# A change to a kernel

A Trainium2 kernel in Tile for eight cores. Each change is traced through the code before it is run; then its result is given, and at the end why.

## The inputs

From the reference program:

~~~python
kernel_name = 'mk_prb_d1_jaxref_r4_2d08ed'
~~~

The reference program's inputs, by name, type and shape, before any split over the cores:

~~~text
L0_attn_x: bfloat16 [4, 1024, 256]
L0_attn_conv_w: bfloat16 [256, 1, 4]
L0_attn_conv_b: bfloat16 [256]
L0_attn_Wd: bfloat16 [256, 256]
L0_attn_bd: bfloat16 [256]
L0_attn_Wb: bfloat16 [16, 256]
L0_attn_Wc: bfloat16 [16, 256]
L0_attn_log_a: bfloat16 [256, 16]
L0_attn_Wg: bfloat16 [256, 256]
L0_attn_bg: bfloat16 [256]
L0_attn_Wo: bfloat16 [256, 256]
L0_attn_bo: bfloat16 [256]
L0_ffn_kernel: bfloat16 [256, 256]
L0_ffn_bias: bfloat16 [256]
L0_ffn_a: bfloat16 [256, 16]
L0_ffn_b: bfloat16 [16, 256]
~~~

## The kernel

This version passes the check below.

~~~python
import numpy as np
import ml_dtypes
from concourse import bass, mybir
from concourse.libnrt import (
    PhysicalAddress,
    get_dma_mask_from_physical,
    logical_to_physical_core_id,
)
F32 = mybir.dt.float32
BF16 = mybir.dt.bfloat16
ACT = mybir.ActivationFunctionType
ALU = mybir.AluOpType
AX = mybir.AxisListType
P = 128
D = 256
N = 16
T = 1024
CH = 256
NCH = T // CH
G = 16
GB = 4
TPC = CH // P
GT = G // GB
W = CH + 2
MAGIC = 12582912.0
def input_shard_spec():
    half = ("hbm",)
    return {
        "L0_attn_x": (("core_a", "core_b"), None, None),
        "L0_attn_Wd": ("hbm", None),
        "L0_attn_bd": ("hbm",),
        "L0_attn_log_a": ("hbm", None),
        "L0_attn_Wg": ("hbm", None),
        "L0_attn_bg": ("hbm",),
    }
def _mask(src_phys, dst_phys, count, taken):
    free = get_dma_mask_from_physical(src_phys, dst_phys) & ~taken
    mine = [e for e in range(16) if free >> e & 1][:count]
    assert len(mine) == count
    return sum(1 << e for e in mine)
def _arm_info(arm):
    slot = arm.node_id_4
    lg = arm.logical
    chip = lg - lg % 8
    phys = [logical_to_physical_core_id(chip + r, slot, trn_type="TRN2") for r in range(8)]
    return lg % 8, phys
def _send(nc, cc, arm, targets, sem, src_of, dst_of, count=None):
    me, phys = _arm_info(arm)
    taken = 0
    transfers = []
    per = count or 16 // len(targets(me))
    order = sorted(targets(me), key=lambda r: get_dma_mask_from_physical(phys[me], phys[r]).bit_count())
    for r in order:
        m = _mask(phys[me], phys[r], per, taken)
        taken |= m
        pa = PhysicalAddress.from_phys(phys[r], node_id=arm.node_id_4)
        transfers.append(
            bass.RemoteDMATransfer(
                dma_engine_mask=m,
                srcs=[src_of(me, r)],
                dsts=[bass.Dst(dst_of(me, r), rid=pa.rid, pnc=pa.pnc, write_sem=sem.sem)],
                alu_op=bass.HOSTGEN_ALU_COPY,
            )
        )
    cc.remote_dma_fused(transfers)
def kernel(tc, ins, outs):
    import contextlib
    nc = tc.nc
    x = ins["L0_attn_x"]
    out = outs[0]
    pool_eng = mybir.EngineType.Pool
    E = mybir.EngineType
    eye_np = np.eye(P, dtype=ml_dtypes.bfloat16)
    ef_np = np.zeros((P, G * P + 248), dtype=ml_dtypes.bfloat16)
    for j in range(G * P):
        ef_np[j // N, j] = 1
    for k in range(P):
        ef_np[k, G * P + 120 + k // N] = 1
    eye_d = nc.inline_tensor(eye_np, name="eye_c")
    ef_d = nc.inline_tensor(ef_np, name="ef_c")
    with contextlib.ExitStack() as st:
        const = st.enter_context(tc.tile_pool(name="const", bufs=1))
        ps = st.enter_context(tc.tile_pool(name="ps", bufs=4, space=bass.MemoryType.PSUM))
        ps_y = st.enter_context(tc.tile_pool(name="psy", bufs=2, space=bass.MemoryType.PSUM))
        ps_o = st.enter_context(tc.tile_pool(name="pso", bufs=2, space=bass.MemoryType.PSUM))
        def ctile(shape, dtype, name):
            return const.tile(shape, dtype, name=name)
        zbuf = ctile([P, NCH, 2, P], BF16, "zbuf")
        gbuf = ctile([P, NCH, 8, D], BF16, "gbuf")
        nc.gpsimd.memset(gbuf[:].rearrange("p a b c -> p (a b c)").bitcast(F32), 0.0)
        cc = st.enter_context(
            tc.collective(replica_groups=[list(range(8))], shared_outs=[zbuf[:], gbuf[:]], sems=2 * NCH)
        )
        st.enter_context(tc.manual_schedule(engines={E.Activation, E.DVE, E.Pool, E.PE, E.SP}))
        nc.scalar.preload_act_table_set("natural_log_exp_and_others")
        xs = ctile([P, T // P, D], BF16, "xs")
        xv = x[0].rearrange("(j p) d -> p j d", p=P)
        nc.sync.dma_start(out=xs[:, 0:2, :], in_=xv[:, 0:2, :])
        ident = ctile([P, P], BF16, "ident")
        nc.scalar.dma_start(out=ident[:], in_=eye_d[:, :])
        cw = ctile([P, 2, 4], BF16, "cw")
        nc.scalar.dma_start(out=cw[:], in_=ins["L0_attn_conv_w"].rearrange("(h p) o k -> p h (o k)", p=P))
        nc.sync.dma_start(out=xs[:, 2:5, :], in_=xv[:, 2:5, :])
        nc.sync.dma_start(out=xs[:, 5:8, :], in_=xv[:, 5:8, :])
        cbt = ctile([P, 2], BF16, "cbt")
        nc.scalar.dma_start(out=cbt[:], in_=ins["L0_attn_conv_b"].rearrange("(h p) -> p h", p=P))
        wd = ctile([P, D], BF16, "wd")
        nc.sync.dma_start(out=wd[:], in_=ins["L0_attn_Wd"][:, :])
        wbc = ctile([2 * N, D], BF16, "wbc")
        nc.scalar.dma_start(out=wbc[0:N, :], in_=ins["L0_attn_Wb"][:, :])
        nc.sync.dma_start(out=wbc[N : 2 * N, :], in_=ins["L0_attn_Wc"][:, :])
        kern = ctile([P, 2, D], BF16, "kern")
        nc.gpsimd.dma_start(out=kern[:], in_=ins["L0_ffn_kernel"].rearrange("(h p) f -> p h f", p=P))
        bdg = ctile([P, 2], BF16, "bdg")
        nc.gpsimd.dma_start(out=bdg[:, 0:1], in_=ins["L0_attn_bd"].rearrange("(p o) -> p o", o=1))
        nc.gpsimd.dma_start(out=bdg[:, 1:2], in_=ins["L0_attn_bg"].rearrange("(p o) -> p o", o=1))
        la = ctile([G, P], BF16, "la")
        nc.sync.dma_start(out=la[:], in_=ins["L0_attn_log_a"].rearrange("(g e) n -> g (e n)", g=G))
        ef = ctile([P, G * P + 248], BF16, "ef")
        nc.sync.dma_start(out=ef[:], in_=ef_d[:, :])
        wg = ctile([P, D], BF16, "wg")
        nc.sync.dma_start(out=wg[:], in_=ins["L0_attn_Wg"][:, :])
        wo = ctile([P, 2, D], BF16, "wo")
        nc.sync.dma_start(out=wo[:], in_=ins["L0_attn_Wo"].rearrange("(h p) f -> p h f", p=P))
        fa = ctile([P, 2, N], BF16, "fa")
        nc.sync.dma_start(out=fa[:], in_=ins["L0_ffn_a"].rearrange("(h p) r -> p h r", p=P))
        fb = ctile([N, D], BF16, "fb")
        nc.sync.dma_start(out=fb[:], in_=ins["L0_ffn_b"][:, :])
        brow = ctile([2, 2, D], BF16, "brow")
        nc.sync.dma_start(
            out=brow[0:1], in_=ins["L0_ffn_bias"].rearrange("(o d) -> o d", o=1).unsqueeze(1).to_broadcast([1, 2, D])
        )
        nc.sync.dma_start(
            out=brow[1:2], in_=ins["L0_attn_bo"].rearrange("(o d) -> o d", o=1).unsqueeze(1).to_broadcast([1, 2, D])
        )
        par_s = nc.sync.partition_id() % 2
        par_v = nc.vector.partition_id() % 2
        par_p = nc.gpsimd.partition_id() % 2
        xres = ctile([P, NCH, D], BF16, "xres")
        xr4 = x[0].rearrange("(c q p) d -> q p c d", c=NCH, q=2)
        nc.sync.dma_start(out=xres[:], in_=xr4[bass.ds(par_s, 1)].squeeze(0))
        epst = ctile([P, 1], F32, "epst")
        nc.vector.memset(epst[:], 1e-5)
        xnT = ctile([P, 2, T + 4], BF16, "xnT")
        nc.vector.memset(xnT[:, :, 0:4], 0.0)
        ones2 = ctile([2, P], BF16, "ones2")
        nc.vector.memset(ones2[:], 1.0)
        ones1 = ctile([1, P], BF16, "ones1")
        nc.vector.memset(ones1[:], 1.0)
        NB = 8
        das, bts, hts, hcs = [], [], [], []
        for k in range(NB):
            da = ctile([P, GB, W], BF16, f"da{k}")
            nc.gpsimd.memset(da[:, :, 0:2], 0.0)
            das.append(da)
            bt = ctile([P, GB, W], BF16, f"bt{k}")
            nc.gpsimd.memset(bt[:, :, 0:2], 0.0)
            bts.append(bt)
        for k in range(4):
            hts.append(ctile([P, GB, W], BF16, f"ht{k}"))
            hcs.append(ctile([P, GB, CH], BF16, f"hc{k}"))
        urs = [ctile([P, GB, CH], BF16, f"ur{k}") for k in range(NCH * GT)]
        stats = ctile([P, T // P, 6], F32, "stats")
        mv = ctile([P, T // P, 2], F32, "mv")
        rstd = ctile([P, T // P], F32, "rstd")
        xn = ctile([P, T // P, D], BF16, "xn")
        def ln_stats(j):
            nc.vector.bn_stats(stats[:, j, :], xs[:, j, :])
            nc.vector.bn_aggr(mv[:, j, :], stats[:, j, :])
        def ln_rstd(j0, j1):
            nc.scalar.activation(rstd[:, j0:j1], mv[:, j0:j1, 1], ACT.Ln, bias=epst[:, 0:1])
            nc.scalar.activation(rstd[:, j0:j1], rstd[:, j0:j1], ACT.Exp, scale=-0.5)
        def ln_apply(j):
            nc.vector.tensor_scalar(
                xn[:, j, :], xs[:, j, :], mv[:, j, 0:1], rstd[:, j : j + 1], ALU.subtract, ALU.mult
            )
        def ptile():
            return ps.tile([P, 1024], BF16, name="pt", tag="ps")
        def pf32(name):
            return ps.tile([P, 512], F32, name=name, tag="ps")
        def xn_transpose(j0, j1, h, pt, o):
            for k, j in enumerate(range(j0, j1)):
                nc.tensor.transpose(pt[:, o + k * P : o + (k + 1) * P], xn[:, j, h * P : (h + 1) * P], ident[:])
        for j in (0, 1):
            ln_stats(j)
        ln_rstd(0, 2)
        cwd = ctile([P, 2, 4, P], BF16, "cwd")
        cwf = ctile([P, 2, 4], F32, "cwf")
        nc.gpsimd.tensor_copy(cwf[:], cw[:])
        for h in range(2):
            for k in range(4):
                nc.gpsimd.tensor_scalar(cwd[:, h, k, :], ident[:], cwf[:, h, k : k + 1], None, ALU.mult)
        cb = ctile([P, 2], F32, "cb")
        nc.gpsimd.tensor_copy(cb[:], cbt[:])
        bd = ctile([P, 2], F32, "bd")
        nc.gpsimd.tensor_copy(bd[:], bdg[:])
        nc.gpsimd.tensor_scalar(bd[:, 1:2], bd[:, 1:2], 0.5, None, ALU.mult)
        ln_stats(2)
        for j in (0, 1):
            ln_apply(j)
        pt = ptile()
        for h in range(2):
            xn_transpose(0, 2, h, pt, h * CH)
        nc.scalar.copy(xnT[:, 1, 4 : 4 + CH], pt[:, CH : 2 * CH])
        nc.vector.tensor_copy(xnT[:, 0, 4 : 4 + CH], pt[:, 0:CH])
        xc = ctile([P, 2, T], BF16, "xc")
        def conv(h, c0, c1, pc):
            for k in range(4):
                nc.tensor.matmul(
                    pc, cwd[:, h, k, :], xnT[:, h, 1 + k + c0 : 1 + k + c1], start=(k == 0), stop=(k == 3)
                )
        for j in range(3, 8):
            ln_stats(j)
        ln_rstd(2, 8)
        for h in range(2):
            pc = pf32("pc")
            conv(h, 0, CH, pc[:, 0:CH])
            nc.scalar.activation(xc[:, h, 0:CH], pc[:, 0:CH], ACT.Silu, bias=cb[:, h : h + 1])
        wT = ctile([P, 2, 2, P], BF16, "wT")
        wbcT = ctile([P, 2, 2, 8, N], BF16, "wbcT")
        pt = ptile()
        for h in range(2):
            nc.tensor.transpose(pt[:, h * P : (h + 1) * P], wd[:, h * P : (h + 1) * P], ident[:])
        for h in range(2):
            nc.tensor.transpose(pt[:, 256 + h * 32 : 288 + h * 32], wbc[:, h * P : (h + 1) * P], ident[0:32, 0:32])
        nc.vector.tensor_copy(wT[:, 0].rearrange("p b c -> p (b c)"), pt[:, 0 : 2 * P])
        for i in range(2):
            for h in range(2):
                nc.vector.tensor_copy(
                    wbcT[:, i, h],
                    pt[:, 256 + h * 32 + i * N : 256 + h * 32 + (i + 1) * N].unsqueeze(1).to_broadcast([P, 8, N]),
                )
        dt = ctile([P, T], BF16, "dt")
        u = ctile([P, T], BF16, "u")
        brep = ctile([P, T], BF16, "brep")
        crep = ctile([P, T], BF16, "crep")
        def delta(c0, c1):
            pd = pf32("pd")
            for h in range(2):
                nc.tensor.matmul(pd[:, 0 : c1 - c0], wT[:, 0, h, :], xc[:, h, c0:c1], start=(h == 0), stop=(h == 1))
            nc.scalar.activation(dt[:, c0:c1], pd[:, 0 : c1 - c0], ACT.Softplus, bias=bd[:, 0:1])
        def umul(c0, c1):
            nc.vector.tensor_tensor(
                u[:, c0:c1], dt[:, c0:c1], xc[:, bass.ds(par_v, 1), c0:c1].squeeze(1), ALU.mult
            )
        def proj(i, c0, c1, copy):
            pb = pf32("pb")
            for h in range(2):
                nc.tensor.matmul(
                    pb[:, 0 : c1 - c0], wbcT[:, i, h].rearrange("p a b -> p (a b)"), xc[:, h, c0:c1],
                    start=(h == 0), stop=(h == 1),
                )
            copy((brep, crep)[i][:, c0:c1], pb[:, 0 : c1 - c0])
        def spread(i):
            c, gb = divmod(i, GT)
            for k in range(GB):
                g = gb * GB + k
                nc.sync.dma_start(
                    out=urs[i][:, k, :],
                    in_=u[8 * g : 8 * g + 8, c * CH : (c + 1) * CH].unsqueeze(1).to_broadcast([8, N, CH]),
                )
        delta(0, CH)
        proj(0, 0, CH, nc.vector.tensor_copy)
        umul(0, CH)
        for i in range(GT):
            spread(i)
        proj(1, 0, CH, nc.vector.tensor_copy)
        for j in range(2, 8):
            ln_apply(j)
        for h in range(2):
            pt = ptile()
            xn_transpose(2, 8, h, pt, 0)
            nc.vector.tensor_copy(xnT[:, h, 4 + CH : 4 + T], pt[:, 0 : T - CH])
        pt = ptile()
        nc.tensor.transpose(pt[:, 0:G], la[:], ident[0:G, 0:G])
        acol = ctile([P, G], F32, "acol")
        nc.scalar.activation(acol[:], pt[:, 0:G], ACT.Exp)
        nc.vector.tensor_scalar(acol[:], acol[:], -1.0, None, ALU.mult)
        def decay(i):
            c, gb = divmod(i, GT)
            da = das[i % NB]
            for k2 in range(GB // 2):
                pdr = pf32("pdr")
                for k in range(2):
                    g = gb * GB + 2 * k2 + k
                    nc.tensor.matmul(
                        pdr[:, k * CH : (k + 1) * CH], ef[:, g * P : (g + 1) * P], dt[:, c * CH : (c + 1) * CH],
                        start=True, stop=True,
                    )
                for k in range(2):
                    g = gb * GB + 2 * k2 + k
                    nc.scalar.activation(
                        da[:, 2 * k2 + k, 2:W], pdr[:, k * CH : (k + 1) * CH], ACT.Exp, scale=acol[:, g : g + 1]
                    )
        def bmul(i, eng):
            sl = slice(i // GT * CH, (i // GT + 1) * CH)
            eng.tensor_tensor(
                bts[i % NB][:, :, 2:W], urs[i][:], brep[:, sl].unsqueeze(1).to_broadcast([P, GB, CH]), ALU.mult
            )
        def scan(i):
            ht = hts[i % 4]
            nc.vector.tensor_tensor_scan(
                ht[:].rearrange("p g t -> p (g t)"), das[i % NB][:].rearrange("p g t -> p (g t)"),
                bts[i % NB][:].rearrange("p g t -> p (g t)"), 0.0, ALU.mult, ALU.add,
            )
            if i + GT < NCH * GT:
                nc.vector.tensor_copy(bts[(i + GT) % NB][:, :, 1], ht[:, :, W - 1])
        def cmul(i, eng):
            sl = slice(i // GT * CH, (i // GT + 1) * CH)
            eng.tensor_tensor(
                hcs[i % 4][:], hts[i % 4][:, :, 2:W], crep[:, sl].unsqueeze(1).to_broadcast([P, GB, CH]), ALU.mult
            )
        pys = {}
        def reduce(i):
            c, gb = divmod(i, GT)
            if gb == 0:
                pys[c] = ps_y.tile([P, CH], F32, name="py", tag="py")
            for k in range(GB):
                g = gb * GB + k
                nc.tensor.matmul(
                    pys[c][:], ef[:, G * P + 120 - 8 * g : G * P + 248 - 8 * g], hcs[i % 4][:, k, :],
                    start=(g == 0), stop=(g == G - 1),
                )
        for i in range(2):
            decay(i)
        pcs = []
        for h in range(2):
            pc = ps_o.tile([P, 512], F32, name="pcb", tag="po")
            conv(h, CH, 3 * CH, pc[:])
            pcs.append(pc)
        for i in range(2, GT):
            decay(i)
        bmul(0, nc.vector)
        scan(0)
        cmul(0, nc.gpsimd)
        bmul(1, nc.vector)
        scan(1)
        cmul(1, nc.gpsimd)
        for h in range(2):
            nc.scalar.activation(xc[:, h, CH : 3 * CH], pcs[h][:], ACT.Silu, bias=cb[:, h : h + 1])
        pc = pf32("pc")
        for h in range(2):
            conv(h, 3 * CH, T, pc[:, h * CH : (h + 1) * CH])
            nc.scalar.activation(xc[:, h, 3 * CH : T], pc[:, h * CH : (h + 1) * CH], ACT.Silu, bias=cb[:, h : h + 1])
        delta(CH, 3 * CH)
        delta(3 * CH, T)
        reduce(0)
        bmul(2, nc.vector)
        scan(2)
        cmul(2, nc.gpsimd)
        bmul(3, nc.vector)
        umul(CH, 3 * CH)
        umul(3 * CH, T)
        for i in range(GT, NCH * GT):
            spread(i)
        proj(0, CH, 3 * CH, nc.scalar.copy)
        decay(GT)
        proj(1, CH, 3 * CH, nc.scalar.copy)
        decay(GT + 1)
        reduce(1)
        scan(3)
        cmul(3, nc.gpsimd)
        proj(0, 3 * CH, T, nc.scalar.copy)
        proj(1, 3 * CH, T, nc.scalar.copy)
        reduce(2)
        gate = ctile([P, T], F32, "gate")
        pt = ptile()
        for h in range(2):
            nc.tensor.transpose(pt[:, h * P : (h + 1) * P], wg[:, h * P : (h + 1) * P], ident[:])
        nc.scalar.copy(wT[:, 1].rearrange("p b c -> p (b c)"), pt[:, 0 : 2 * P])
        for c in range(2):
            pg = pf32("pg")
            for h in range(2):
                nc.tensor.matmul(
                    pg[:], wT[:, 1, h, :], xnT[:, h, 4 + c * 512 : 4 + (c + 1) * 512], start=(h == 0), stop=(h == 1)
                )
            nc.scalar.activation(gate[:, c * 512 : (c + 1) * 512], pg[:], ACT.Tanh, bias=bd[:, 1:2], scale=0.5)
        amax = ctile([P, 1], BF16, "amax")
        nc.vector.tensor_reduce(amax[:], kern[:].rearrange("p a b -> p (a b)"), AX.X, ALU.max, apply_absolute_value=True)
        pt = ptile()
        nc.tensor.transpose(pt[0:1, 0:P], amax[:], ident[:])
        am1 = ctile([1, 1], BF16, "am1")
        nc.vector.tensor_reduce(am1[:], pt[0:1, 0:P], AX.X, ALU.max)
        pm = pf32("pm")
        nc.tensor.matmul(pm[:, 0:1], ones1[:], am1[:], start=True, stop=True)
        sc = ctile([P, 1], F32, "sc")
        nc.vector.tensor_scalar(sc[:], pm[:, 0:1], float(np.float32(1.0) / np.float32(7.0)), None, ALU.mult)
        isc = ctile([P, 1], F32, "isc")
        nc.vector.reciprocal(isc[:], sc[:])
        qf = ctile([P, 2, D], F32, "qf")
        nc.vector.tensor_scalar(qf[:], kern[:], isc[:, 0:1], None, ALU.mult)
        nc.vector.tensor_scalar(qf[:], qf[:], MAGIC, None, ALU.add)
        nc.vector.tensor_scalar(qf[:], qf[:], -MAGIC, -8.0, ALU.add, ALU.max)
        nc.vector.tensor_scalar(qf[:], qf[:], 7.0, sc[:, 0:1], ALU.min, ALU.mult)
        faT = ctile([N, 2, P], BF16, "faT")
        pt = ptile()
        for h in range(2):
            nc.tensor.transpose(pt[0:N, h * P : (h + 1) * P], fa[:, h, :], ident[:])
        nc.scalar.copy(faT[:].rearrange("p a b -> p (a b)"), pt[0:N, 0 : 2 * P])
        weff = ctile([P, 2, D], BF16, "weff")
        pl = pf32("pl")
        for h in range(2):
            nc.tensor.matmul(pl[:, h * D : (h + 1) * D], faT[:, h, :], fb[:], start=True, stop=True)
        nc.vector.tensor_tensor(weff[:].rearrange("p a b -> p (a b)"), pl[:], qf[:].rearrange("p a b -> p (a b)"), ALU.add)
        woT = ctile([P, 2, D], BF16, "woT")
        pt = ptile()
        for h in range(2):
            for e in range(2):
                nc.tensor.transpose(pt[:, h * D + e * P : h * D + (e + 1) * P], wo[:, e, h * P : (h + 1) * P], ident[:])
        nc.scalar.activation(woT[:].rearrange("p a b -> p (a b)"), pt[:, 0 : 2 * D], ACT.Copy, scale=0.5)
        xo = ctile([P, 2, NCH, P], BF16, "xo")
        xw = xnT[:, :, 4 : 4 + T].rearrange("p h (c q t) -> p h c q t", c=NCH, q=2)
        nc.gpsimd.tensor_copy(xo[:].unsqueeze(3), xw[:, :, :, bass.ds(par_p, 1), :])
        po = []
        for k in range(NCH // 2):
            o = ps_o.tile([P, 2, D], F32, name="po", tag="po")
            nc.tensor.matmul(
                o[:].rearrange("p a b -> p (a b)"), ones2[:], brow[:].rearrange("p a b -> p (a b)"),
                start=True, stop=False, skip_group_check=True,
            )
            for j in range(2):
                po.append(o[:, j, :])
                for h in range(2):
                    nc.tensor.matmul(
                        o[:, j, :], xo[:, h, 2 * k + j, :], weff[:, h, :], start=False, stop=False, skip_group_check=True
                    )
        z = ctile([P, T], BF16, "z")
        osb = ctile([P, NCH, D], BF16, "osb")
        ov = out.rearrange("b (c q p) d -> c q p b d", c=NCH, q=2)
        def zmul(c):
            sl = slice(c * CH, (c + 1) * CH)
            nc.vector.scalar_tensor_tensor(z[:, sl], gate[:, sl], 1.0, pys[c][:], ALU.add, ALU.mult)
        def zsend(c):
            for arm in tc.SwitchCoreId([pool_eng], n=512):
                _send(
                    nc, cc, arm,
                    lambda me: [me - me % 2, me - me % 2 + 1],
                    cc.sems[2 * c],
                    lambda me, r: z[:, c * CH + (r % 2) * P : c * CH + (r % 2 + 1) * P],
                    lambda me, r: zbuf[:, c, me % 2, :],
                )
            cc.wait_inc(cc.sems[2 * c], 16, acquire=[zbuf[:, c]])
        def omul(c):
            for h in range(2):
                nc.tensor.matmul(
                    po[c], zbuf[:, c, h, :], woT[:, h, :], start=False, stop=True, skip_group_check=True
                )
            nc.vector.tensor_tensor(osb[:, c], po[c], xres[:, c], ALU.add)
        def osend(c):
            for arm in tc.SwitchCoreId([pool_eng], n=512):
                _send(
                    nc, cc, arm,
                    lambda me: [me - me % 8],
                    cc.sems[2 * c + 1],
                    lambda me, r: osb[:, c],
                    lambda me, r: gbuf[:, c, me, :],
                    count=2,
                )
                if arm.logical % 8 == 0:
                    cc.wait_inc(cc.sems[2 * c + 1], 16, acquire=[gbuf[:, c]])
        def store(c):
            gv = gbuf[:, c].rearrange("p (b q) d -> p b q d", q=2)
            for q in range(2):
                (nc.sync, nc.scalar)[q if c == NCH - 1 else 0].dma_start(out=ov[c, q], in_=gv[:, :, q, :])
        NI = NCH * GT
        for i in range(GT, NI):
            if i + 2 < NI:
                decay(i + 2)
            bmul(i, nc.vector)
            scan(i)
            cmul(i, nc.vector if i == NI - 1 else nc.gpsimd)
            reduce(i - 1)
            c, r = divmod(i, GT)
            if c > 0 and r == 1:
                zmul(c - 1)
                zsend(c - 1)
            if c > 0 and r == 2:
                omul(c - 1)
                osend(c - 1)
            if c > 1 and r == 0:
                store(c - 2)
        reduce(NI - 1)
        zmul(NCH - 1)
        zsend(NCH - 1)
        store(NCH - 2)
        omul(NCH - 1)
        osend(NCH - 1)
        store(NCH - 1)
~~~

## The check

Each version is built for the chip and then run in the instruction-level simulator with its race detector on. The run must end, and the outputs must be finite and agree with the reference within bounds. A version can fail by a data race, a semaphore race, a deadlock, NaN or inf, wrong values, a read of memory that it has not written, or a refusal by the build. The simulator fills memory that was never written with NaN and refuses most reads of bytes that still belong to an earlier tile. Tile gives a tile its slot at its first write; tiles of one tag take their slots in the order in which the code first writes them, while other ready work may be reordered; a deadlock over slots is found when the kernel is built.

## Change 1, to the kernel above

~~~diff
--- before.py
+++ after.py
@@ -70,14 +70,12 @@
     out = outs[0]
     pool_eng = mybir.EngineType.Pool
     E = mybir.EngineType
-    eye_np = np.eye(P, dtype=ml_dtypes.bfloat16)
-    ef_np = np.zeros((P, G * P + 248), dtype=ml_dtypes.bfloat16)
-    for j in range(G * P):
-        ef_np[j // N, j] = 1
+    k_np = np.zeros((P, P + 248), dtype=ml_dtypes.bfloat16)
     for k in range(P):
-        ef_np[k, G * P + 120 + k // N] = 1
-    eye_d = nc.inline_tensor(eye_np, name="eye_c")
-    ef_d = nc.inline_tensor(ef_np, name="ef_c")
+        k_np[k, k] = 1
+        k_np[k, P + 120 + k // N] = 1
+    k_d = nc.inline_tensor(k_np, name="k_c")
+    ud = nc.dram_tensor("u_bounce", [NCH, 8, G, CH], BF16)
     with contextlib.ExitStack() as st:
         const = st.enter_context(tc.tile_pool(name="const", bufs=1))
         ps = st.enter_context(tc.tile_pool(name="ps", bufs=4, space=bass.MemoryType.PSUM))
@@ -87,52 +85,42 @@
             return const.tile(shape, dtype, name=name)
         zbuf = ctile([P, NCH, 2, P], BF16, "zbuf")
         gbuf = ctile([P, NCH, 8, D], BF16, "gbuf")
-        nc.gpsimd.memset(gbuf[:].rearrange("p a b c -> p (a b c)").bitcast(F32), 0.0)
         cc = st.enter_context(
             tc.collective(replica_groups=[list(range(8))], shared_outs=[zbuf[:], gbuf[:]], sems=2 * NCH)
         )
         st.enter_context(tc.manual_schedule(engines={E.Activation, E.DVE, E.Pool, E.PE, E.SP}))
         nc.scalar.preload_act_table_set("natural_log_exp_and_others")
+        def ld(eng, shape, src, name, dst=None):
+            t = ctile(shape, BF16, name)
+            eng.dma_start(out=t[:] if dst is None else dst(t), in_=src)
+            return t
         xs = ctile([P, T // P, D], BF16, "xs")
         xv = x[0].rearrange("(j p) d -> p j d", p=P)
         nc.sync.dma_start(out=xs[:, 0:2, :], in_=xv[:, 0:2, :])
-        ident = ctile([P, P], BF16, "ident")
-        nc.scalar.dma_start(out=ident[:], in_=eye_d[:, :])
-        cw = ctile([P, 2, 4], BF16, "cw")
-        nc.scalar.dma_start(out=cw[:], in_=ins["L0_attn_conv_w"].rearrange("(h p) o k -> p h (o k)", p=P))
+        kst = ld(nc.scalar, [P, P + 248], k_d[:, :], "kst")
+        ident = kst[:, 0:P]
+        cw = ld(nc.gpsimd, [P, 2, 4], ins["L0_attn_conv_w"].rearrange("(h p) o k -> p h (o k)", p=P), "cw")
         nc.sync.dma_start(out=xs[:, 2:5, :], in_=xv[:, 2:5, :])
         nc.sync.dma_start(out=xs[:, 5:8, :], in_=xv[:, 5:8, :])
-        cbt = ctile([P, 2], BF16, "cbt")
-        nc.scalar.dma_start(out=cbt[:], in_=ins["L0_attn_conv_b"].rearrange("(h p) -> p h", p=P))
-        wd = ctile([P, D], BF16, "wd")
-        nc.sync.dma_start(out=wd[:], in_=ins["L0_attn_Wd"][:, :])
+        wd = ld(nc.sync, [P, D], ins["L0_attn_Wd"][:, :], "wd")
         wbc = ctile([2 * N, D], BF16, "wbc")
-        nc.scalar.dma_start(out=wbc[0:N, :], in_=ins["L0_attn_Wb"][:, :])
+        nc.sync.dma_start(out=wbc[0:N, :], in_=ins["L0_attn_Wb"][:, :])
         nc.sync.dma_start(out=wbc[N : 2 * N, :], in_=ins["L0_attn_Wc"][:, :])
-        kern = ctile([P, 2, D], BF16, "kern")
-        nc.gpsimd.dma_start(out=kern[:], in_=ins["L0_ffn_kernel"].rearrange("(h p) f -> p h f", p=P))
+        la = ld(nc.sync, [G, P], ins["L0_attn_log_a"].rearrange("(g e) n -> g (e n)", g=G), "la")
+        cbt = ld(nc.gpsimd, [P, 2], ins["L0_attn_conv_b"].rearrange("(h p) -> p h", p=P), "cbt")
         bdg = ctile([P, 2], BF16, "bdg")
         nc.gpsimd.dma_start(out=bdg[:, 0:1], in_=ins["L0_attn_bd"].rearrange("(p o) -> p o", o=1))
         nc.gpsimd.dma_start(out=bdg[:, 1:2], in_=ins["L0_attn_bg"].rearrange("(p o) -> p o", o=1))
-        la = ctile([G, P], BF16, "la")
-        nc.sync.dma_start(out=la[:], in_=ins["L0_attn_log_a"].rearrange("(g e) n -> g (e n)", g=G))
-        ef = ctile([P, G * P + 248], BF16, "ef")
-        nc.sync.dma_start(out=ef[:], in_=ef_d[:, :])
-        wg = ctile([P, D], BF16, "wg")
-        nc.sync.dma_start(out=wg[:], in_=ins["L0_attn_Wg"][:, :])
-        wo = ctile([P, 2, D], BF16, "wo")
-        nc.sync.dma_start(out=wo[:], in_=ins["L0_attn_Wo"].rearrange("(h p) f -> p h f", p=P))
-        fa = ctile([P, 2, N], BF16, "fa")
-        nc.sync.dma_start(out=fa[:], in_=ins["L0_ffn_a"].rearrange("(h p) r -> p h r", p=P))
-        fb = ctile([N, D], BF16, "fb")
-        nc.sync.dma_start(out=fb[:], in_=ins["L0_ffn_b"][:, :])
+        kern = ld(nc.sync, [P, 2, D], ins["L0_ffn_kernel"].rearrange("(h p) f -> p h f", p=P), "kern")
+        wg = ld(nc.sync, [P, D], ins["L0_attn_Wg"][:, :], "wg")
+        wo = ld(nc.sync, [P, 2, D], ins["L0_attn_Wo"].rearrange("(h p) f -> p h f", p=P), "wo")
+        fa = ld(nc.sync, [P, 2, N], ins["L0_ffn_a"].rearrange("(h p) r -> p h r", p=P), "fa")
+        fb = ld(nc.sync, [N, D], ins["L0_ffn_b"][:, :], "fb")
         brow = ctile([2, 2, D], BF16, "brow")
-        nc.sync.dma_start(
-            out=brow[0:1], in_=ins["L0_ffn_bias"].rearrange("(o d) -> o d", o=1).unsqueeze(1).to_broadcast([1, 2, D])
-        )
-        nc.sync.dma_start(
-            out=brow[1:2], in_=ins["L0_attn_bo"].rearrange("(o d) -> o d", o=1).unsqueeze(1).to_broadcast([1, 2, D])
-        )
+        for k, nm in enumerate(("L0_ffn_bias", "L0_attn_bo")):
+            nc.sync.dma_start(
+                out=brow[k : k + 1], in_=ins[nm].rearrange("(o d) -> o d", o=1).unsqueeze(1).to_broadcast([1, 2, D])
+            )
         par_s = nc.sync.partition_id() % 2
         par_v = nc.vector.partition_id() % 2
         par_p = nc.gpsimd.partition_id() % 2
@@ -148,17 +136,14 @@
         ones1 = ctile([1, P], BF16, "ones1")
         nc.vector.memset(ones1[:], 1.0)
         NB = 8
-        das, bts, hts, hcs = [], [], [], []
-        for k in range(NB):
-            da = ctile([P, GB, W], BF16, f"da{k}")
-            nc.gpsimd.memset(da[:, :, 0:2], 0.0)
-            das.append(da)
-            bt = ctile([P, GB, W], BF16, f"bt{k}")
-            nc.gpsimd.memset(bt[:, :, 0:2], 0.0)
-            bts.append(bt)
-        for k in range(4):
-            hts.append(ctile([P, GB, W], BF16, f"ht{k}"))
-            hcs.append(ctile([P, GB, CH], BF16, f"hc{k}"))
+        da_all = ctile([P, NB, GB, W], BF16, "da")
+        bt_all = ctile([P, NB, GB, W], BF16, "bt")
+        for t in (da_all, bt_all):
+            nc.gpsimd.memset(t[:, :, :, 0:2], 0.0)
+        das = [da_all[:, k] for k in range(NB)]
+        bts = [bt_all[:, k] for k in range(NB)]
+        hts = [ctile([P, GB, W], BF16, f"ht{k}") for k in range(4)]
+        hcs = [ctile([P, GB, CH], BF16, f"hc{k}") for k in range(4)]
         urs = [ctile([P, GB, CH], BF16, f"ur{k}") for k in range(NCH * GT)]
         stats = ctile([P, T // P, 6], F32, "stats")
         mv = ctile([P, T // P, 2], F32, "mv")
@@ -180,16 +165,16 @@
             return ps.tile([P, 512], F32, name=name, tag="ps")
         def xn_transpose(j0, j1, h, pt, o):
             for k, j in enumerate(range(j0, j1)):
-                nc.tensor.transpose(pt[:, o + k * P : o + (k + 1) * P], xn[:, j, h * P : (h + 1) * P], ident[:])
+                nc.tensor.transpose(pt[:, o + k * P : o + (k + 1) * P], xn[:, j, h * P : (h + 1) * P], ident)
         for j in (0, 1):
             ln_stats(j)
         ln_rstd(0, 2)
-        cwd = ctile([P, 2, 4, P], BF16, "cwd")
-        cwf = ctile([P, 2, 4], F32, "cwf")
-        nc.gpsimd.tensor_copy(cwf[:], cw[:])
-        for h in range(2):
-            for k in range(4):
-                nc.gpsimd.tensor_scalar(cwd[:, h, k, :], ident[:], cwf[:, h, k : k + 1], None, ALU.mult)
+        esel = ctile([P, G * P], BF16, "esel")
+        for k in range(2):
+            nc.gpsimd.tensor_copy(
+                esel[:, k * 1024 : (k + 1) * 1024].rearrange("p (a b) -> p a b", b=N),
+                ident[:, k * 64 : (k + 1) * 64].unsqueeze(2).to_broadcast([P, 64, N]),
+            )
         cb = ctile([P, 2], F32, "cb")
         nc.gpsimd.tensor_copy(cb[:], cbt[:])
         bd = ctile([P, 2], F32, "bd")
@@ -202,6 +187,12 @@
         for h in range(2):
             xn_transpose(0, 2, h, pt, h * CH)
         nc.scalar.copy(xnT[:, 1, 4 : 4 + CH], pt[:, CH : 2 * CH])
+        cwd = ctile([P, 2, 4, P], BF16, "cwd")
+        cwf = ctile([P, 2, 4], F32, "cwf")
+        nc.vector.tensor_copy(cwf[:], cw[:])
+        for h in range(2):
+            for k in range(4):
+                nc.vector.tensor_scalar(cwd[:, h, k, :], ident, cwf[:, h, k : k + 1], None, ALU.mult)
         nc.vector.tensor_copy(xnT[:, 0, 4 : 4 + CH], pt[:, 0:CH])
         xc = ctile([P, 2, T], BF16, "xc")
         def conv(h, c0, c1, pc):
@@ -212,17 +203,20 @@
         for j in range(3, 8):
             ln_stats(j)
         ln_rstd(2, 8)
+        wT = ctile([P, 2, 2, P], BF16, "wT")
+        wbcT = ctile([P, 2, 2, 8, N], BF16, "wbcT")
+        acol = ctile([P, G], F32, "acol")
+        pt = ptile()
+        for h in range(2):
+            nc.tensor.transpose(pt[:, h * P : (h + 1) * P], wd[:, h * P : (h + 1) * P], ident)
+        for h in range(2):
+            nc.tensor.transpose(pt[:, 256 + h * 32 : 288 + h * 32], wbc[:, h * P : (h + 1) * P], ident[0:32, 0:32])
+        nc.tensor.transpose(pt[:, 320 : 320 + G], la[:], ident[0:G, 0:G])
+        nc.scalar.activation(acol[:], pt[:, 320 : 320 + G], ACT.Exp)
         for h in range(2):
             pc = pf32("pc")
             conv(h, 0, CH, pc[:, 0:CH])
             nc.scalar.activation(xc[:, h, 0:CH], pc[:, 0:CH], ACT.Silu, bias=cb[:, h : h + 1])
-        wT = ctile([P, 2, 2, P], BF16, "wT")
-        wbcT = ctile([P, 2, 2, 8, N], BF16, "wbcT")
-        pt = ptile()
-        for h in range(2):
-            nc.tensor.transpose(pt[:, h * P : (h + 1) * P], wd[:, h * P : (h + 1) * P], ident[:])
-        for h in range(2):
-            nc.tensor.transpose(pt[:, 256 + h * 32 : 288 + h * 32], wbc[:, h * P : (h + 1) * P], ident[0:32, 0:32])
         nc.vector.tensor_copy(wT[:, 0].rearrange("p b c -> p (b c)"), pt[:, 0 : 2 * P])
         for i in range(2):
             for h in range(2):
@@ -230,6 +224,7 @@
                     wbcT[:, i, h],
                     pt[:, 256 + h * 32 + i * N : 256 + h * 32 + (i + 1) * N].unsqueeze(1).to_broadcast([P, 8, N]),
                 )
+        nc.vector.tensor_scalar(acol[:], acol[:], -1.0, None, ALU.mult)
         dt = ctile([P, T], BF16, "dt")
         u = ctile([P, T], BF16, "u")
         brep = ctile([P, T], BF16, "brep")
@@ -259,34 +254,33 @@
                     out=urs[i][:, k, :],
                     in_=u[8 * g : 8 * g + 8, c * CH : (c + 1) * CH].unsqueeze(1).to_broadcast([8, N, CH]),
                 )
-        delta(0, CH)
-        proj(0, 0, CH, nc.vector.tensor_copy)
-        umul(0, CH)
-        for i in range(GT):
-            spread(i)
-        proj(1, 0, CH, nc.vector.tensor_copy)
-        for j in range(2, 8):
-            ln_apply(j)
-        for h in range(2):
-            pt = ptile()
-            xn_transpose(2, 8, h, pt, 0)
-            nc.vector.tensor_copy(xnT[:, h, 4 + CH : 4 + T], pt[:, 0 : T - CH])
-        pt = ptile()
-        nc.tensor.transpose(pt[:, 0:G], la[:], ident[0:G, 0:G])
-        acol = ctile([P, G], F32, "acol")
-        nc.scalar.activation(acol[:], pt[:, 0:G], ACT.Exp)
-        nc.vector.tensor_scalar(acol[:], acol[:], -1.0, None, ALU.mult)
+        def bounce(c):
+            nc.sync.dma_start(
+                out=ud[c].rearrange("e g t -> g e t"), in_=u[:, c * CH : (c + 1) * CH]
+            )
+        def spread2(i):
+            c, gb = divmod(i, GT)
+            nc.sync.dma_start(
+                out=urs[i][:].rearrange("p k t -> p (k t)"),
+                in_=ud[c, :, gb * GB : (gb + 1) * GB, :]
+                .rearrange("e k t -> e (k t)").unsqueeze(1).to_broadcast([8, N, GB * CH]),
+            )
+        def gsel(g):
+            return esel[:, g * P : (g + 1) * P]
+        def replicate(src, i, k2, name):
+            c, gb = divmod(i, GT)
+            pr = pf32(name)
+            for k in range(2):
+                nc.tensor.matmul(
+                    pr[:, k * CH : (k + 1) * CH], gsel(gb * GB + 2 * k2 + k), src[:, c * CH : (c + 1) * CH],
+                    start=True, stop=True,
+                )
+            return pr
         def decay(i):
-            c, gb = divmod(i, GT)
+            gb = i % GT
             da = das[i % NB]
             for k2 in range(GB // 2):
-                pdr = pf32("pdr")
-                for k in range(2):
-                    g = gb * GB + 2 * k2 + k
-                    nc.tensor.matmul(
-                        pdr[:, k * CH : (k + 1) * CH], ef[:, g * P : (g + 1) * P], dt[:, c * CH : (c + 1) * CH],
-                        start=True, stop=True,
-                    )
+                pdr = replicate(dt, i, k2, "pdr")
                 for k in range(2):
                     g = gb * GB + 2 * k2 + k
                     nc.scalar.activation(
@@ -297,133 +291,172 @@
             eng.tensor_tensor(
                 bts[i % NB][:, :, 2:W], urs[i][:], brep[:, sl].unsqueeze(1).to_broadcast([P, GB, CH]), ALU.mult
             )
+        def bmul_ps(i):
+            sl = slice(i // GT * CH, (i // GT + 1) * CH)
+            for k2 in range(GB // 2):
+                pu = replicate(u, i, k2, "pu")
+                nc.vector.tensor_tensor(
+                    bts[i % NB][:, 2 * k2 : 2 * k2 + 2, 2:W], pu[:].rearrange("p (k t) -> p k t", k=2),
+                    brep[:, sl].unsqueeze(1).to_broadcast([P, 2, CH]), ALU.mult,
+                )
         def scan(i):
-            ht = hts[i % 4]
             nc.vector.tensor_tensor_scan(
-                ht[:].rearrange("p g t -> p (g t)"), das[i % NB][:].rearrange("p g t -> p (g t)"),
-                bts[i % NB][:].rearrange("p g t -> p (g t)"), 0.0, ALU.mult, ALU.add,
-            )
+                hts[i % 4][:].rearrange("p g t -> p (g t)"), das[i % NB].rearrange("p g t -> p (g t)"),
+                bts[i % NB].rearrange("p g t -> p (g t)"), 0.0, ALU.mult, ALU.add,
+            )
+        def carry(i):
             if i + GT < NCH * GT:
-                nc.vector.tensor_copy(bts[(i + GT) % NB][:, :, 1], ht[:, :, W - 1])
-        def cmul(i, eng):
+                nc.vector.tensor_copy(bts[(i + GT) % NB][:, :, 1], hts[i % 4][:, :, W - 1])
+        def cmul(i, eng, k0=0, k1=GB):
             sl = slice(i // GT * CH, (i // GT + 1) * CH)
             eng.tensor_tensor(
-                hcs[i % 4][:], hts[i % 4][:, :, 2:W], crep[:, sl].unsqueeze(1).to_broadcast([P, GB, CH]), ALU.mult
+                hcs[i % 4][:, k0:k1], hts[i % 4][:, k0:k1, 2:W],
+                crep[:, sl].unsqueeze(1).to_broadcast([P, k1 - k0, CH]), ALU.mult,
             )
         pys = {}
-        def reduce(i):
+        def reduce(i, k0=0, k1=GB):
             c, gb = divmod(i, GT)
-            if gb == 0:
+            if gb == 0 and k0 == 0:
                 pys[c] = ps_y.tile([P, CH], F32, name="py", tag="py")
-            for k in range(GB):
+            for k in range(k0, k1):
                 g = gb * GB + k
                 nc.tensor.matmul(
-                    pys[c][:], ef[:, G * P + 120 - 8 * g : G * P + 248 - 8 * g], hcs[i % 4][:, k, :],
+                    pys[c][:], kst[:, P + 120 - 8 * g : P + 248 - 8 * g], hcs[i % 4][:, k, :],
                     start=(g == 0), stop=(g == G - 1),
                 )
-        for i in range(2):
-            decay(i)
+        delta(0, CH)
+        proj(0, 0, CH, nc.vector.tensor_copy)
+        proj(1, 0, CH, nc.vector.tensor_copy)
+        for j in range(2, 8):
+            ln_apply(j)
+        for h in range(2):
+            pt = ptile()
+            xn_transpose(2, 8, h, pt, 0)
+            nc.vector.tensor_copy(xnT[:, h, 4 + CH : 4 + T], pt[:, 0 : T - CH])
+        umul(0, CH)
+        spread(2)
+        spread(3)
+        amax = ctile([P, 1], BF16, "amax")
+        nc.vector.tensor_reduce(amax[:], kern[:].rearrange("p a b -> p (a b)"), AX.X, ALU.max, apply_absolute_value=True)
+        bmul_ps(0)
+        decay(0)
+        bmul_ps(1)
+        decay(1)
+        decay(2)
         pcs = []
         for h in range(2):
             pc = ps_o.tile([P, 512], F32, name="pcb", tag="po")
             conv(h, CH, 3 * CH, pc[:])
             pcs.append(pc)
-        for i in range(2, GT):
-            decay(i)
-        bmul(0, nc.vector)
+            if h == 0:
+                decay(3)
+        pc2 = pf32("pc")
+        for h in range(2):
+            conv(h, 3 * CH, T, pc2[:, h * CH : (h + 1) * CH])
         scan(0)
         cmul(0, nc.gpsimd)
-        bmul(1, nc.vector)
-        scan(1)
-        cmul(1, nc.gpsimd)
-        for h in range(2):
-            nc.scalar.activation(xc[:, h, CH : 3 * CH], pcs[h][:], ACT.Silu, bias=cb[:, h : h + 1])
-        pc = pf32("pc")
-        for h in range(2):
-            conv(h, 3 * CH, T, pc[:, h * CH : (h + 1) * CH])
-            nc.scalar.activation(xc[:, h, 3 * CH : T], pc[:, h * CH : (h + 1) * CH], ACT.Silu, bias=cb[:, h : h + 1])
-        delta(CH, 3 * CH)
-        delta(3 * CH, T)
-        reduce(0)
         bmul(2, nc.vector)
-        scan(2)
-        cmul(2, nc.gpsimd)
-        bmul(3, nc.vector)
-        umul(CH, 3 * CH)
-        umul(3 * CH, T)
-        for i in range(GT, NCH * GT):
-            spread(i)
-        proj(0, CH, 3 * CH, nc.scalar.copy)
-        decay(GT)
-        proj(1, CH, 3 * CH, nc.scalar.copy)
-        decay(GT + 1)
-        reduce(1)
-        scan(3)
-        cmul(3, nc.gpsimd)
-        proj(0, 3 * CH, T, nc.scalar.copy)
-        proj(1, 3 * CH, T, nc.scalar.copy)
-        reduce(2)
-        gate = ctile([P, T], F32, "gate")
+        carry(0)
         pt = ptile()
-        for h in range(2):
-            nc.tensor.transpose(pt[:, h * P : (h + 1) * P], wg[:, h * P : (h + 1) * P], ident[:])
-        nc.scalar.copy(wT[:, 1].rearrange("p b c -> p (b c)"), pt[:, 0 : 2 * P])
-        for c in range(2):
-            pg = pf32("pg")
-            for h in range(2):
-                nc.tensor.matmul(
-                    pg[:], wT[:, 1, h, :], xnT[:, h, 4 + c * 512 : 4 + (c + 1) * 512], start=(h == 0), stop=(h == 1)
-                )
-            nc.scalar.activation(gate[:, c * 512 : (c + 1) * 512], pg[:], ACT.Tanh, bias=bd[:, 1:2], scale=0.5)
-        amax = ctile([P, 1], BF16, "amax")
-        nc.vector.tensor_reduce(amax[:], kern[:].rearrange("p a b -> p (a b)"), AX.X, ALU.max, apply_absolute_value=True)
-        pt = ptile()
-        nc.tensor.transpose(pt[0:1, 0:P], amax[:], ident[:])
+        nc.tensor.transpose(pt[0:1, 0:P], amax[:], ident)
         am1 = ctile([1, 1], BF16, "am1")
         nc.vector.tensor_reduce(am1[:], pt[0:1, 0:P], AX.X, ALU.max)
         pm = pf32("pm")
         nc.tensor.matmul(pm[:, 0:1], ones1[:], am1[:], start=True, stop=True)
+        scan(1)
+        cmul(1, nc.gpsimd)
+        bmul(3, nc.vector)
+        carry(1)
         sc = ctile([P, 1], F32, "sc")
         nc.vector.tensor_scalar(sc[:], pm[:, 0:1], float(np.float32(1.0) / np.float32(7.0)), None, ALU.mult)
         isc = ctile([P, 1], F32, "isc")
         nc.vector.reciprocal(isc[:], sc[:])
+        for h in range(2):
+            nc.scalar.activation(xc[:, h, CH : 3 * CH], pcs[h][:], ACT.Silu, bias=cb[:, h : h + 1])
+        for h in range(2):
+            nc.scalar.activation(xc[:, h, 3 * CH : T], pc2[:, h * CH : (h + 1) * CH], ACT.Silu, bias=cb[:, h : h + 1])
+        delta(CH, 3 * CH)
+        delta(3 * CH, T)
+        proj(0, CH, 3 * CH, nc.scalar.copy)
+        scan(2)
+        cmul(2, nc.gpsimd)
+        reduce(0)
+        reduce(1)
+        carry(2)
+        scan(3)
+        cmul(3, nc.gpsimd)
+        umul(CH, 3 * CH)
+        umul(3 * CH, T)
+        for c in range(1, NCH):
+            bounce(c)
+        for i in range(GT + 2, NCH * GT):
+            spread2(i)
+        bmul_ps(GT)
+        decay(GT)
+        carry(3)
+        bmul_ps(GT + 1)
+        proj(1, CH, 3 * CH, nc.scalar.copy)
+        decay(GT + 1)
+        reduce(2)
+        proj(0, 3 * CH, T, nc.scalar.copy)
+        proj(1, 3 * CH, T, nc.scalar.copy)
+        gate = ctile([P, T], F32, "gate")
+        pt = ptile()
+        for h in range(2):
+            nc.tensor.transpose(pt[:, h * P : (h + 1) * P], wg[:, h * P : (h + 1) * P], ident)
+        nc.scalar.copy(wT[:, 1].rearrange("p b c -> p (b c)"), pt[:, 0 : 2 * P])
+        def gates(c):
+            pg = pf32("pg")
+            for h in range(2):
+                nc.tensor.matmul(
+                    pg[:], wT[:, 1, h, :], xnT[:, h, 4 + c * 512 : 4 + (c + 1) * 512], start=(h == 0), stop=(h == 1)
+                )
+            nc.scalar.activation(gate[:, c * 512 : (c + 1) * 512], pg[:], ACT.Tanh, bias=bd[:, 1:2], scale=0.5)
         qf = ctile([P, 2, D], F32, "qf")
-        nc.vector.tensor_scalar(qf[:], kern[:], isc[:, 0:1], None, ALU.mult)
-        nc.vector.tensor_scalar(qf[:], qf[:], MAGIC, None, ALU.add)
-        nc.vector.tensor_scalar(qf[:], qf[:], -MAGIC, -8.0, ALU.add, ALU.max)
-        nc.vector.tensor_scalar(qf[:], qf[:], 7.0, sc[:, 0:1], ALU.min, ALU.mult)
-        faT = ctile([N, 2, P], BF16, "faT")
-        pt = ptile()
-        for h in range(2):
-            nc.tensor.transpose(pt[0:N, h * P : (h + 1) * P], fa[:, h, :], ident[:])
-        nc.scalar.copy(faT[:].rearrange("p a b -> p (a b)"), pt[0:N, 0 : 2 * P])
-        weff = ctile([P, 2, D], BF16, "weff")
-        pl = pf32("pl")
-        for h in range(2):
-            nc.tensor.matmul(pl[:, h * D : (h + 1) * D], faT[:, h, :], fb[:], start=True, stop=True)
-        nc.vector.tensor_tensor(weff[:].rearrange("p a b -> p (a b)"), pl[:], qf[:].rearrange("p a b -> p (a b)"), ALU.add)
-        woT = ctile([P, 2, D], BF16, "woT")
-        pt = ptile()
-        for h in range(2):
-            for e in range(2):
-                nc.tensor.transpose(pt[:, h * D + e * P : h * D + (e + 1) * P], wo[:, e, h * P : (h + 1) * P], ident[:])
-        nc.scalar.activation(woT[:].rearrange("p a b -> p (a b)"), pt[:, 0 : 2 * D], ACT.Copy, scale=0.5)
+        nc.gpsimd.tensor_scalar(qf[:], kern[:], isc[:, 0:1], None, ALU.mult)
+        nc.gpsimd.tensor_scalar(qf[:], qf[:], MAGIC, None, ALU.add)
+        nc.gpsimd.tensor_scalar(qf[:], qf[:], -MAGIC, -8.0, ALU.add, ALU.max)
+        nc.gpsimd.tensor_scalar(qf[:], qf[:], 7.0, sc[:, 0:1], ALU.min, ALU.mult)
         xo = ctile([P, 2, NCH, P], BF16, "xo")
         xw = xnT[:, :, 4 : 4 + T].rearrange("p h (c q t) -> p h c q t", c=NCH, q=2)
         nc.gpsimd.tensor_copy(xo[:].unsqueeze(3), xw[:, :, :, bass.ds(par_p, 1), :])
+        faT = ctile([N, 2, P], BF16, "faT")
+        weff = ctile([P, 2, D], BF16, "weff")
+        woT = ctile([P, 2, D], BF16, "woT")
+        def ffn_transposes():
+            pt = ptile()
+            for h in range(2):
+                nc.tensor.transpose(pt[0:N, h * P : (h + 1) * P], fa[:, h, :], ident)
+            nc.scalar.copy(faT[:].rearrange("p a b -> p (a b)"), pt[0:N, 0 : 2 * P])
+            pt = ptile()
+            for h in range(2):
+                for e in range(2):
+                    nc.tensor.transpose(
+                        pt[:, h * D + e * P : h * D + (e + 1) * P], wo[:, e, h * P : (h + 1) * P], ident
+                    )
+            nc.scalar.activation(woT[:].rearrange("p a b -> p (a b)"), pt[:, 0 : 2 * D], ACT.Copy, scale=0.5)
+        def ffn_weights():
+            pl = pf32("pl")
+            for h in range(2):
+                nc.tensor.matmul(pl[:, h * D : (h + 1) * D], faT[:, h, :], fb[:], start=True, stop=True)
+            nc.vector.tensor_tensor(
+                weff[:].rearrange("p a b -> p (a b)"), pl[:], qf[:].rearrange("p a b -> p (a b)"), ALU.add
+            )
         po = []
-        for k in range(NCH // 2):
-            o = ps_o.tile([P, 2, D], F32, name="po", tag="po")
-            nc.tensor.matmul(
-                o[:].rearrange("p a b -> p (a b)"), ones2[:], brow[:].rearrange("p a b -> p (a b)"),
-                start=True, stop=False, skip_group_check=True,
-            )
-            for j in range(2):
-                po.append(o[:, j, :])
-                for h in range(2):
-                    nc.tensor.matmul(
-                        o[:, j, :], xo[:, h, 2 * k + j, :], weff[:, h, :], start=False, stop=False, skip_group_check=True
-                    )
+        def base():
+            for k in range(NCH // 2):
+                o = ps_o.tile([P, 2, D], F32, name="po", tag="po")
+                nc.tensor.matmul(
+                    o[:].rearrange("p a b -> p (a b)"), ones2[:], brow[:].rearrange("p a b -> p (a b)"),
+                    start=True, stop=False, skip_group_check=True,
+                )
+                for j in range(2):
+                    po.append(o[:, j, :])
+                    for h in range(2):
+                        nc.tensor.matmul(
+                            o[:, j, :], xo[:, h, 2 * k + j, :], weff[:, h, :],
+                            start=False, stop=False, skip_group_check=True,
+                        )
         z = ctile([P, T], BF16, "z")
         osb = ctile([P, NCH, D], BF16, "osb")
         ov = out.rearrange("b (c q p) d -> c q p b d", c=NCH, q=2)
@@ -454,23 +487,36 @@
                     cc.sems[2 * c + 1],
                     lambda me, r: osb[:, c],
                     lambda me, r: gbuf[:, c, me, :],
-                    count=2,
+                    count=8,
                 )
                 if arm.logical % 8 == 0:
-                    cc.wait_inc(cc.sems[2 * c + 1], 16, acquire=[gbuf[:, c]])
+                    cc.wait_inc(cc.sems[2 * c + 1], 64, acquire=[gbuf[:, c]])
         def store(c):
             gv = gbuf[:, c].rearrange("p (b q) d -> p b q d", q=2)
             for q in range(2):
                 (nc.sync, nc.scalar)[q if c == NCH - 1 else 0].dma_start(out=ov[c, q], in_=gv[:, :, q, :])
         NI = NCH * GT
+        on_pool = {8, 11, 13}
         for i in range(GT, NI):
             if i + 2 < NI:
                 decay(i + 2)
-            bmul(i, nc.vector)
             scan(i)
-            cmul(i, nc.vector if i == NI - 1 else nc.gpsimd)
+            if i + 2 in on_pool:
+                bmul(i + 2, nc.gpsimd)
+            if i < NI - 1:
+                cmul(i, nc.gpsimd)
+            if i + 2 < NI and i + 2 not in on_pool:
+                bmul(i + 2, nc.vector)
+            carry(i)
             reduce(i - 1)
             c, r = divmod(i, GT)
+            if i == GT:
+                gates(0)
+                ffn_transposes()
+            if i == GT + 1:
+                gates(1)
+                ffn_weights()
+                base()
             if c > 0 and r == 1:
                 zmul(c - 1)
                 zsend(c - 1)
@@ -479,7 +525,9 @@
                 osend(c - 1)
             if c > 1 and r == 0:
                 store(c - 2)
-        reduce(NI - 1)
+        for k in range(0, GB, 2):
+            cmul(NI - 1, nc.vector, k, k + 2)
+            reduce(NI - 1, k, k + 2)
         zmul(NCH - 1)
         zsend(NCH - 1)
         store(NCH - 2)
~~~

### Trace

1. Hunks in order.
- Constants: `eye_d`/`ef_d` become one `k_np` [128, 376]; new DRAM tensor `ud` [4, 8, 16, 256].
- The `gbuf` memset goes; loads move between queues; `ident` becomes a view of `kst`.
- `das`/`bts` become views of `da_all`/`bt_all`.
- `esel` is built on Pool; `cwd` moves to DVE; the `la` transpose joins the `wd`/`wbc` bank at columns 320–335.
- `bounce`, `spread2`, `replicate` and `bmul_ps` are new (tag `ps`); `carry` is split from `scan`; `cmul` and `reduce` take ranges.
- The prologue is reordered; `qf` moves to Pool; gates and FFN weights move into the loop (tags `ps`, `po`).
- `osend` changes to count 8 and wait 64; `bmul` runs two ahead, with `on_pool = {8, 11, 13}`.

2. Constants. Old selector: `ef_np[j // N, j] = 1`. New `esel` copies `ident[:, k*64:(k+1)*64]` broadcast by 16. Column 0 takes ident column 0, column 1023 takes 63, column 1024 takes 64, column 2047 takes 127. So row j//16 is one, as before. The reduce slice for g=0 is `kst[:, 248:376]`, for g=15 `kst[:, 128:256]`. The ones sit at 248 + k//16, which is output column 8g + k//16. All slices stay inside 376 columns.

3. `gbuf`. On core 0, `gbuf[:, c, me, :]` receives me = 0..7, all eight slots. Cores 1–7 receive nothing, since the only target is `me - me % 8`. Yet `store(c)` runs on every core. Is this a read of unwritten bytes? Locally on cores 1–7, yes: the memset was the only local writer.
In the passing code those cores stored zeros, which cannot agree with a nonzero reference. The compared output is therefore core 0's alone. `gbuf` is also still declared in `shared_outs`, exactly as `zbuf` is, which never had a memset. Whether the simulator polices a plain DMA copy of such bytes on the other cores is not in the printed lines. This stays an open risk.

4. `osend` semaphore. Eight senders with eight engines each give 64 increments, and `cc.wait_inc(..., 64)` matches; before it was 8×2 = 16. Each c has its own semaphore `2c+1`, so no other increment can fill it. `_mask` needs 8 free bits towards core 0. `zsend` already finds 8+8 for the pair, but masks towards farther cores are not printed, so the assertion cannot be evaluated.

5. DRAM bounce. `ud[c].rearrange("e g t -> g e t")` is written from `u` partition 8g+e. `spread2` reads `ud[c, :, gb*4:gb*4+4, :]` as [8, 16, 1024] into 128×1024, so partition 16e+n receives u of row 8g+e, matching `spread`. Element counts agree: 16·8·256 = 128·256 and 8·16·1024 = 128·1024.
Order: both DMAs are on SP. The Trainium skill says the same queue does not order a dependent DMA; a completion wait is needed. No wait is written by hand between these two DMAs; semaphores are generated from tracked accesses, and the same handle `ud` appears on both sides. If DRAM tensors outside a pool were not tracked, this would race. Nothing printed shows that they are untracked.

6. Who fills `urs`? `spread(2)`, `spread(3)` cover 2 and 3; `spread2` covers 6..15. `bmul` reads 2, 3 and i+2 = 6..15. Chunks 0, 1, 4, 5 use `bmul_ps`, which reads PSUM `pu` and SBUF `brep`: one PSUM input, on DVE, legal. `bounce(c)` follows `umul(CH, 3*CH)` and `umul(3*CH, T)`, so `u` is complete.

7. Scan carry. `da` columns 0–1 are zero, so h at column 1 equals `bt` column 1. `carry(0)` writes `bts[4]` column 1 before scan(4); carry(3) writes `bts[7]` before scan(7); carry(4) writes `bts[0]` before scan(8), after scan(0) read it. `bmul` writes only columns 2:W. `carry(i)` reads `hts[i % 4]` before scan(i+4) overwrites it. At i = 15 the guard skips. Closed by the order on DVE and the guard.

8. Double use of `bts`. At i=6, `bmul(8, nc.gpsimd)` fills slot 0, whose last reader was scan(0). At i=9 slot 3 (11), at i=11 slot 5 (13); every slot was scanned earlier. `bts[i % NB]` keeps distance 8.

9. Slots of tag `ps`, four buffers. Early order: pt(xn), pt(wd…), pc, pc, pd, pb, pb, pt, pt. pd takes the first pt's slot, freed by the xnT copies. The first pb takes the wd slot, freed by the wT/wbcT copies, which precede the pb copy on DVE. Later: pc2, pt(amax), pm, then two pd. Is there a cycle through pc2? Its SiLUs precede `delta(CH, 3*CH)` on ACT and need only PE results already issued; pt and pm are read on DVE after scan(0) and scan(1). No circle forms.

10. Tags `po` and `py`. The two `pcb` are read by SiLU before `base()` at i=5, so two `po` slots are free. `pys[2]` is first written by reduce(8) at i=9, after zmul(0) at i=5. `reduce(NI-1, 2, 4)` has gb=3 and creates no tile.

11. Loop heads. At i=4 gates(0) writes gate 0:512; zmul(0) and zmul(1) use it. gates(1) at i=5 precedes zmul(2). `omul(0)` at i=6 follows `base`, which fills `po`, and `ffn_transposes`, which fills `woT`. `base` needs `xo` and `weff`; Pool issues qf and xo before cmul(4). isc comes from DVE before scan(2), so Pool is not waiting on itself.

12. Engine legality. Pool touches `kern`, `isc`, `sc`, `qf`, `esel`: all SBUF, as rule three of PSUM in the Trainium skill requires. `pm` is read by DVE. ACT and DVE both read the wd bank (exp of columns 320–335, then copies); the Trainium skill calls concurrent reads a collision, but same-bank pairs of two engines within one tile are serialized. These transposes never accumulate, so sharing that bank loses no sum.

13. Tail. `cmul(15)` runs in halves on DVE, each followed by its reduce; g = 12,13 then 14,15, with stop at 15. Then zmul(3) reads a complete `pys[3]`.

14. Weighing. Arithmetic, slot order and carries all close. Open: the unwritten `gbuf` on cores 1–7 (NaN or unwritten read), then the ordering through `ud`, then the mask of 8 engines. Riskiest new access is `store` of `gbuf`; on core 0 it is closed by `acquire=[gbuf[:, c]]` after 64 increments, and only core 0's output can be the compared one. The forecast is a pass, with real doubt.

Verdict before the run: it passes the check (chance of passing: 60 in 100).

### Result

The version read memory that it had not written, or went out of bounds.

~~~text
concourse.bass_interp.WorkerFailure: Worker process crashed during simulation: 5 (exit code 1), 6 (exit code 1), 7 (exit code 1)
Worker 5 raised RuntimeError: Attempt to read data for sbuf tensor gbuf_107 (id: 7) accessed memory that's uninitialized
(The other workers' errors are in this exception's `raised`, and on stderr.)
~~~

## Trying a fix

Step 3 found it: `gbuf_107` in worker 5's error is `gbuf`, whose local memset the change removed. Workers 6 and 7 also crashed; their texts are not printed, but likely match. `store(c)` still reads `gbuf` everywhere, so the initial fill must return, before the collective opens.

~~~diff
--- before.py
+++ after.py
@@ -86,4 +86,5 @@
         zbuf = ctile([P, NCH, 2, P], BF16, "zbuf")
         gbuf = ctile([P, NCH, 8, D], BF16, "gbuf")
+        nc.gpsimd.memset(gbuf[:].rearrange("p a b c -> p (a b c)").bitcast(F32), 0.0)
         cc = st.enter_context(
             tc.collective(replica_groups=[list(range(8))], shared_outs=[zbuf[:], gbuf[:]], sems=2 * NCH)
~~~

The memset writes all 4·8·256 BF16 elements of each partition, so `store` on cores 1 to 7 reads zeros, as in the passing kernel; core 0 still waits for 64. It adds no buffer or count. The build, with its engine masks, already got through. A hidden race, for instance through `ud`, or wrong values could still show, but the simulation had apparently reached the stores, so a pass is likely. Chance of passing: 86 in 100.

The patched version passed the check.

The pass confirms that the missing fill stopped the run and that no second fault showed behind it, for instance through `ud`; it does not show what workers 6 and 7 reported, a guess at left-out lines (the patched version was not run on a chip). The patch cures the read and gives up one part of the change, the saved Pool memset. The other place is the unguarded `store(c)`; a core test there was not tried and would leave `out` unwritten on cores 1 to 7.

## Why change 1 failed

The rule that decides is that every core's read counts, whether or not its output is compared. It comes from the stated check, which fails a read of memory that the version has not written. Before the change the memset protected these lines: it gave cores 1 to 7, to which no peer sends a `gbuf` slice, zeros for `store(c)`. Those zeros are defined bytes, not results.

On a chip such a DMA would copy whatever SBUF held on cores 1 to 7 (not run). Core 0, where all eight slices arrive, is unharmed. Whether the other cores' output is used is not printed, so harm is unclear.

The trace in hindsight. Step 3 had the fault in hand: "Is this a read of unwritten bytes? Locally on cores 1–7, yes". It then leaned on "The compared output is therefore core 0's alone", which concerns values, and left the read "an open risk". The check as stated excepts no core and no plain DMA, so `store(c)` without a core test, beside the removed memset, decided the case before the run.

The comparison with `zbuf` in step 3 is false comfort: every core receives both `zbuf` halves of each chunk and acquires them outside any arm test. Step 14 repeats the error by closing the `store` read "on core 0" alone.

The other doubts, the `ud` ordering in step 5 and the eight-engine mask in step 4, sit in lines that the patched version keeps, and it passed the check; that settles nothing for a chip.

To carry over. When a change removes the fill of a buffer that peers write on some cores only, list for every core who writes it before each read that this core runs. A plain DMA copy's read of unwritten SBUF bytes fails this check even where that core's output may not matter.
